# A change to a kernel

A Trainium2 kernel in raw Bass. Each change is traced through the code before it is run; then its result is given, and at the end why.

## The inputs

From the reference program:

~~~python
kernel_name = 'mk_cond_resid_d4_seqx_r2_b9a6c9'
~~~

The reference program's inputs, by name, type and shape:

~~~text
x: float32 [128, 128, 2048]
cond_128: float32 [128, 128]
fside_S_0: float32 [128]
L0_cond_weight: float32 [128, 32, 9]
L0_cond_c_weight: float32 [128, 128]
L1_cond_W0: float32 [128, 128]
L1_cond_b0: float32 [128]
L1_cond_W1: float32 [128, 128]
L1_cond_b1: float32 [128]
L1_cond_W2: float32 [128, 8]
L1_cond_b2: float32 [8]
L1_cond_weight: float32 [8, 128, 128, 1]
L1_cond_bias_k: float32 [8, 128]
L2_cond_W0: float32 [128, 128]
L2_cond_b0: float32 [128]
L2_cond_W1: float32 [128, 128]
L2_cond_b1: float32 [128]
L2_cond_W2: float32 [128, 8]
L2_cond_b2: float32 [8]
L2_cond_weight: float32 [8, 128, 128, 1]
L2_cond_bias_k: float32 [8, 128]
L3_cond_weight: float32 [128, 32, 9]
L3_cond_c_weight: float32 [128, 128]
~~~

## The kernel

This version passes the check below. Parts that the changes do not touch are left out, as marked.

~~~python
import concourse.bass as bass
from concourse import mybir
from contextlib import ExitStack
def cond_resid_kernel(nc: bass.Bass, a, out):
    f32, f32r = mybir.dt.float32, mybir.dt.float32r
    ALU, ACT, AX = mybir.AluOpType, mybir.ActivationFunctionType, mybir.AxisListType
    B, C, L = a["x"].shape
    GROUP = a["W0"].shape[0]
    TAPS = a["W0"].shape[1] // C
    G = C // GROUP
    PH = C // GROUP
    N = L // PH
    BLK = (PH + TAPS - 1) // PH
    HALO = BLK // 2
    K = a["e0"].shape[0]
    KI = K + 1
    DMA = 16
    ODD = 2
    ctx = ExitStack()
    with ctx:
        def sb(name, shape, dt=f32):
            return ctx.enter_context(nc.sbuf_tensor(name, shape, dt))
        def sem(name):
            return ctx.enter_context(nc.semaphore(name))
        x_in = sb("x_in", [C, ODD, L])
        x_ch = sb("x_ch", [C, PH, N])
        x_ph = sb("x_ph", [C, G, N])
        x_hi = sb("x_hi", [C, G, N + 2 * HALO], f32r)
        x_lo = sb("x_lo", [C, G, N + 2 * HALO], f32r)
        x1_ph = sb("x1_ph", [C, G, N])
        x1_ch = sb("x1_ch", [C, PH, N])
        x1_hi = sb("x1_hi", [C, PH, N], f32r)
        x1_lo = sb("x1_lo", [C, PH, N], f32r)
        x3_ch = sb("x3_ch", [C, PH, N])
        x3_ph = sb("x3_ph", [C, G, N])
        x3_hi = sb("x3_hi", [C, G, N + 2 * HALO], f32r)
        x3_lo = sb("x3_lo", [C, G, N + 2 * HALO], f32r)
        x4_ph = sb("x4_ph", [C, G, N])
        x4_ch = sb("x4_ch", [C, PH, N])
        x_out = sb("x_out", [C, ODD, L])
        band = [x_out[:, l, 0:BLK * PH * C].rearrange("r (j g o) -> r j g o", j=BLK * PH, g=G)
                for l in range(2)]
        w_hi = [sb(f"w_hi{l}", [C, BLK, G, C], f32r) for l in range(2)]
        w_lo = [sb(f"w_lo{l}", [C, BLK, G, C], f32r) for l in range(2)]
        expert = [sb(f"expert{l}", [C, KI, C]) for l in range(2)]
        mix = [sb(f"mix{l}", [C, B, KI]) for l in range(2)]
        weighted = sb("weighted", [C, KI, C])
        mixed = [sb(f"mixed{l}", [C, C]) for l in range(2)]
        m_t = sb("m_t", [C, C])
        m_hi = sb("m_hi", [C, C], f32r)
        m_lo = sb("m_lo", [C, C], f32r)
        bias1 = sb("bias1", [C, B])
        bias_l = [sb(f"bias_l{l}", [C, B]) for l in range(2)]
        bias4_ch = sb("bias4_ch", [C, B])
        bias4 = sb("bias4", [C, G, B])
        bias3 = sb("bias3", [C, B])
        carried = sb("carried", [C, B])
# ... lines 58 to 60 left out
        ones = sb("ones", [C, C])
        in_rank = sb("in_rank", [C, GROUP])
        spread_cq = sb("spread_cq", [C, GROUP, PH])
        in_group = sb("in_group", [C, G])
        b2 = sb("b2", [1, 2, K])
        bias_k = sb("bias_k", [K, 2, C])
        top = [sb(f"top{l}", [B, 1]) for l in range(2)]
        total = [sb(f"total{l}", [B, 1]) for l in range(2)]
        share = [sb(f"share{l}", [B, 1]) for l in range(2)]
        att = [sb(f"att{l}", [B, KI]) for l in range(2)]
        att_t = [sb(f"att_t{l}", [K, B]) for l in range(2)]
        att_diag = [t[0:B, :, :].rearrange("p g n -> p (g n)")[:, 0:B * KI] for t in (x1_ch, x4_ch)]
        expert_t = x3_ph[:, :, :].rearrange("p g n -> p (g n)")[:, 0:K * C].rearrange(
            "p (k c) -> p k c", k=K)
        vec_part = x3_ch[:, :, :].rearrange("p q n -> p (q n)")[:, 0:B * K].rearrange(
            "p (b k) -> p b k", k=K)
        spare = x3_ph[:, G // 2:, :].rearrange("p g n -> p (g n)")
        small = spare[:, 0:a["small"].shape[1]]
        columns = iter(range(small.shape[1]))
        def take(width):
            first = [next(columns) for _ in range(width)][0]
            return small[:, first:first + width]
        cond_t, side = take(B), take(1)
        w0, w1, cw, w2, b0, b1 = ([take(width) for l in range(2)] for width in (C, C, C, K, 1, 1))
        spare = x3_ch[:, PH // 2:, :].rearrange("p q n -> p (q n)")
        h1, h2 = ([spare[:, (2 * n + l) * B:(2 * n + l + 1) * B] for l in range(2)] for n in range(2))
        bias4_g = x4_ph[:, 0, 0:G * B].rearrange("p (g b) -> p g b", g=G)
        pair = [ctx.enter_context(nc.psum_tensor(f"pair{n}", [C, 2, N], f32)) for n in range(2)]
        quad = ctx.enter_context(nc.psum_tensor("quad", [C, PH, N], f32))
        bank = [pair[0][:, 0, :], pair[0][:, 1, :], *(quad[:, n, :] for n in range(PH)),
                pair[1][:, 0, :], pair[1][:, 1, :]]
        conv_bank = bank[0:2]
        mid_bank = quad
        m_ps = bank[6][:, 0:C]
        vec_ps = pair[1][:, :, 0:K // 2 * B]
        small_loaded = sem("small_operands_loaded")
        rows_loaded = sem("b2_and_bias_k_loaded")
        experts_loaded = sem("experts_loaded")
        expert_t_loaded = sem("transposed_experts_loaded")
        taps_placed = [sem(f"conv_taps_placed{l}") for l in range(2)]
# ... lines 101 to 133 left out
        x_loaded = [sem(f"x_loaded{n}") for n in range(ODD)]
        x_cut = sem("x_half_cut_in_phases")
        x_moved = sem("x_moved_to_phase_rows")
        x_hi_ready = sem("x_high_ready")
        x_lo_ready = sem("x_low_ready")
        conv1_done = sem("conv1_group_done")
        x1_ready = sem("x1_group_evacuated")
        x1_moved = sem("x1_moved_to_channel_rows")
        mix_ready = sem("mixed_matrices_ready")
        m_done = sem("middle_matrix_in_psum")
        m_ready = sem("middle_matrix_in_sbuf")
        m_split = sem("middle_matrix_split")
        bias3_ready = sem("x3_bias_ready")
        x1_high = sem("x1_phase_high_ready")
        x1_split = sem("x1_phase_split")
        mid_done = sem("middle_phase_done")
        x3_ready = sem("x3_half_evacuated")
        x3_moved = [sem(f"x3_group{g}_moved_to_phase_rows") for g in range(G)]
        x3_high = sem("x3_group_high_ready")
        x3_split = sem("x3_group_split")
        bias4_ready = sem("bias4_ready")
        conv4_done = sem("conv4_group_done")
# ... lines 156 to 159 left out
        ALL_ZEROED = 2 + 4 * 2
        THIRDS = 3
        THIRD = B * KI // THIRDS
        def wait(eng, s, value):
            if not (isinstance(value, int) and value <= 0):
                eng.wait_ge(s, value)
        block = ctx.enter_context(nc.Block())
        @block.sync
        def _(sp):
            def load(b, slot):
                sp.dma_start(x_in[:, slot, :], a["x"][b, :, :]).then_inc(x_loaded[slot], DMA)
            def move_x(b):
                for g in range(G):
                    sp.dma_start(x_ph[:, g, :], x_ch[GROUP * g:GROUP * (g + 1), :, :]
                                 ).then_inc(x_moved, DMA)
            def move_x1(b, g):
                sp.wait_ge(x1_ready, G * b + g + 1)
                sp.dma_start(x1_ch[GROUP * g:GROUP * (g + 1), :, :], x1_ph[:, g, :]
                             ).then_inc(x1_moved, DMA)
            def move_x4(b, g):
                if g == 0:
                    wait(sp, x_joined, 2 * b)
                sp.wait_ge(x4_ready, G * b + g + 1)
                sp.dma_start(x4_ch[GROUP * g:GROUP * (g + 1), :, :], x4_ph[:, g, :]
                             ).then_inc(x4_moved, DMA)
            def store(b, slot):
                sp.dma_start(out[b, :, :], x_out[:, slot, :]).then_inc(x_stored[slot], DMA)
            def move_x3(b):
                sp.wait_ge(x3_ready, 2 * b + 2)
                for g in range(G):
                    sp.dma_start(x3_ph[:, g, :], x3_ch[GROUP * g:GROUP * (g + 1), :, :]
                                 ).then_inc(x3_moved[g], DMA)
            def step(b, slot, whole=True):
                if whole or b >= 1:
                    move_x3(b - 1)
                move_x1(b, 0)
                if whole or b + 1 < B:
                    move_x(b + 1)
                for g in range(1, G):
                    move_x1(b, g)
                if whole or b + 3 < B:
                    load(b + 3, (slot + 3) % ODD)
                for g in range(G):
                    if g == G - 1 and (whole or b >= 2):
                        store(b - 2, slot)
                    if whole or b >= 1:
                        move_x4(b - 1, g)
            def place_taps(l):
                sp.wait_ge(band_zeroed, l + 1)
                taps = a[f"W{l}"].rearrange("c (k g o) -> c k g o", k=TAPS, g=G)
                for p in range(PH):
                    rows, first = slice(p, PH * (GROUP - 1) + p + 1, PH), PH - 1 - p
                    sp.dma_start(band[l][rows, first:first + TAPS, :, :], taps
                                 ).then_inc(taps_placed[l], DMA)
            load(0, 0)
            place_taps(0)
            sp.wait_ge(x_cut, 2)
            move_x(0)
            sp.dma_start(expert_t, a["e0_t"].rearrange("k r c -> r k c")).then_inc(expert_t_loaded, DMA)
            load(1, 1)
            place_taps(1)
# ... lines 221 to 231 left out
            for g in range(1, G):
                move_x4(B - 1, g)
            sp.wait_ge(x_joined, 2 * B)
            store(B - 1, 1)
            for slot in range(ODD):
                sp.wait_ge(x_stored[slot], DMA * B // ODD)
        @block.gpsimd
        def _(pool):
            pool.memset(band[0][:, :, :, :], 0.0).then_inc(band_zeroed, 1)
            pool.memset(ident[:, :], 0.0).then_inc(zeroed, 1)
            pool.memset(ones[:, :], 1.0).then_inc(zeroed, 1)
            for h in (x_hi, x_lo, x3_hi, x3_lo):
                for edge in (h[:, :, 0:HALO], h[:, :, N + HALO:N + 2 * HALO]):
                    pool.memset(edge.bitcast(f32), 0.0).then_inc(zeroed, 1)
            pool.wait_ge(zeroed, ALL_ZEROED)
            pool.affine_select(out=ident[:, :], in_=ident[:, :], compare_op=ALU.not_equal, fill=1.0,
                               base=0, pattern=[[-1, C]], channel_multiplier=1
                               ).then_inc(ident_ready, 1)
            pool.memset(band[1][:, :, :, :], 0.0).then_inc(band_zeroed, 1)
        @block.scalar
        def _(act):
            def cut(b, slot, turn, half):
                if half == 0:
                    act.wait_ge(x_loaded[slot], DMA * (turn + 1))
                    wait(act, x_moved, DMA * G * b)
                phases = slice(half * PH // 2, (half + 1) * PH // 2)
                nc.scalar.copy(x_ch[:, phases, :],
                               x_in[:, slot, :].rearrange("c (n p) -> c p n", p=PH)[:, phases, :]
                               ).then_inc(x_cut, 1)
            def round_x(b):
                act.wait_ge(x_moved, DMA * G * (b + 1))
                wait(act, conv1_done, G * b)
                nc.scalar.copy(x_hi[:, :, HALO:N + HALO], x_ph[:, :, :]).then_inc(x_hi_ready, 1)
            act.dma_start(small, a["small"]).then_inc(small_loaded, DMA)
            act.dma_start(b2[:, :, :], a["b2"]).then_inc(rows_loaded, DMA)
            act.dma_start(bias_k[:, :, :], a["bias_k"]).then_inc(rows_loaded, DMA)
            for l in range(2):
                act.dma_start(expert[l][:, 0:K, :], a[f"e{l}"].rearrange("k r c -> r k c")
                              ).then_inc(experts_loaded, DMA)
            for half in range(2):
                cut(0, 0, 0, half)
            act.wait_ge(small_loaded, DMA)
            for l in range(2):
                act.wait_ge(h1_done, l + 1)
                nc.scalar.activation(h1[l][:, :], bank[l][:, 0:B], ACT.Gelu, bias=b0[l][:, :]
                                     ).then_inc(h1_ready, 1)
            for l in range(2):
                act.wait_ge(h2_done, l + 1)
                nc.scalar.activation(h2[l][:, :], bank[2 + l][:, 0:B], ACT.Gelu, bias=b1[l][:, :]
                                     ).then_inc(h2_ready, 1)
            for l in range(2):
                act.wait_ge(top_ready, l + 1)
                nc.scalar.activation(att[l][:, 0:K], bank[4 + l][0:B, 0:K], ACT.Exp, bias=top[l][:, :],
                                     accum_out=total[l][:, :]).then_inc(exp_ready, 1)
            act.wait_ge(bias4_done, 1)
            nc.scalar.copy(bias4[:, :, :].rearrange("p g b -> p (g b)"), bank[7][:, 0:G * B]
                           ).then_inc(bias4_all, 1)
            round_x(0)
            for l in range(2):
                for n in range(THIRDS):
                    act.wait_ge(mix_done, THIRDS * l + n + 1)
                    nc.scalar.copy(
                        mix[l][:, :, :].rearrange("p b k -> p (b k)")[:, n * THIRD:(n + 1) * THIRD],
                        bank[2 + n][:, 0:THIRD]).then_inc(mix_copied, 1)
            for l in range(2):
                act.wait_ge(bias_l_done, l + 1)
                nc.scalar.copy(bias_l[l][:, :], bank[l][:, 0:B]).then_inc(bias_l_ready, 1)
            def join(b, slot, turn, half):
                if half == 0:
                    act.wait_ge(x4_moved, DMA * G * (b + 1))
                    wait(act, x_stored[slot], DMA * turn)
                phases = slice(half * PH // 2, (half + 1) * PH // 2)
                nc.scalar.copy(x_out[:, slot, :].rearrange("c (n p) -> c p n", p=PH)[:, phases, :],
                               x4_ch[:, phases, :]).then_inc(x_joined, 1)
            def evacuate_x1(b, g):
                if g == 0:
                    wait(act, x1_moved, DMA * G * b)
                act.wait_ge(conv1_done, G * b + g + 1)
                nc.scalar.copy(x1_ph[:, g, :], conv_bank[g % 2]).then_inc(x1_ready, 1)
            def evacuate_x4(b, g):
                if g == 0:
                    act.wait_ge(bias4_ready, b + 1)
                    wait(act, x4_moved, DMA * G * b)
                act.wait_ge(conv4_done, G * b + g + 1)
                nc.scalar.activation(x4_ph[:, g, :], conv_bank[g % 2], ACT.Identity,
                                     bias=bias4_now[:, g:g + 1]).then_inc(x4_ready, 1)
            def evacuate_x3(b):
                act.wait_ge(bias3_ready, b + 1)
                for half in range(2):
                    act.wait_ge(mid_done, PH * b + PH // 2 * (half + 1))
                    phases = slice(half * PH // 2, (half + 1) * PH // 2)
                    nc.scalar.activation(x3_ch[:, phases, :], mid_bank[:, phases, :], ACT.Identity,
                                         bias=bias3_now[:, :]).then_inc(x3_ready, 1)
            def step(b, slot, turn, first=False, last=False):
                evacuate_x1(b, 0)
                if not first:
                    join(b - 2, slot, turn - 1, 0)
                evacuate_x1(b, 1)
                if not first:
                    join(b - 2, slot, turn - 1, 1)
                evacuate_x1(b, 2)
                evacuate_x1(b, 3)
                for g in range(G):
                    if not (isinstance(b, int) and b == 0):
                        evacuate_x4(b - 1, g)
                    if g == 0 and not (last and slot == 1):
                        round_x(b + 1)
                    if not last and g in (1, 2):
                        cut(b + 2, slot, turn + 1, g - 1)
                evacuate_x3(b)
            for half in range(2):
                cut(1, 1, 0, half)
            for b in range(2 * ODD):
                step(b, b % ODD, b // ODD, first=(b < 2))
                if b == 1:
                    act.wait_ge(w_lo_ready, 2 * PH)
            with act.Fori(2, B // ODD - 1) as i:
                for odd in range(ODD):
# ... lines 350 to 359 left out
        def _(dve):
# ... lines 361 to 369 left out
            for l in range(2):
                nc.vector.tensor_copy(expert[l][:, K, :], ident[:, :]).then_inc(eye_ready, 1)
                nc.vector.memset(att[l][:, K:KI], 1.0).then_inc(eye_ready, 1)
            dve.wait_ge(small_loaded, DMA)
            for l, to in enumerate((bias1, bias4_ch)):
# ... lines 375 to 381 left out
            def low_x(b):
                dve.wait_ge(x_hi_ready, b + 1)
                nc.vector.tensor_tensor(x_lo[:, :, HALO:N + HALO], x_ph[:, :, :],
                                        x_hi[:, :, HALO:N + HALO].bitcast(f32), ALU.subtract
                                        ).then_inc(x_lo_ready, 1)
            def add_residual(l):
                dve.wait_ge(taps_placed[l], DMA * PH)
                for q in range(PH):
                    column = band[l][:, PH * HALO + PH - 1 - q, :, :]
                    same = ident[:, :].rearrange("r (o q) -> r q o", q=PH)[:, q, :]
                    nc.vector.tensor_tensor(column, column,
                                            same.unsqueeze(1).broadcast_to([C, G, GROUP]), ALU.add
                                            ).then_inc(band_ready, 1)
            def columns_of(l, q):
                return (band[l][:, PH - 1 - q:PH * (BLK - 1) + PH - q:PH, :, :],
                        *(w[l][:, :, :, :].rearrange("r m g (o q) -> r q m g o", q=PH)[:, q]
                          for w in (w_hi, w_lo)))
            def high_weights(l):
                dve.wait_ge(band_ready, PH * (l + 1))
                for q in range(PH):
                    whole, high, _ = columns_of(l, q)
                    nc.vector.tensor_copy(high, whole).then_inc(w_hi_ready, 1)
            def low_weights(l):
                dve.wait_ge(w_hi_ready, PH * (l + 1))
                for q in range(PH):
                    whole, high, low = columns_of(l, q)
                    nc.vector.tensor_tensor(low, whole, high.bitcast(f32), ALU.subtract
                                            ).then_inc(w_lo_ready, 1)
# ... lines 410 to 428 left out
            for l in range(2):
                dve.wait_ge(att_t_done, l + 1)
                nc.vector.tensor_copy(att_t[l][:, :], bank[l][0:K, 0:B]).then_inc(att_t_ready, 1)
            def carry_bias(l):
                of, to = ((bias1, carried), (carried, bias3))[l]
                dve.wait_ge(vec_done, l + 1)
                for h in range(2):
                    ks = slice(h * K // 2, (h + 1) * K // 2)
                    nc.vector.tensor_tensor(vec_part[:, :, ks], mix[l][:, :, ks],
                                            vec_ps[:, h, :].rearrange("p (k b) -> p b k", b=B),
                                            ALU.mult).then_inc(vec_weighted, 1)
                dve.wait_ge(vec_weighted, 2 * l + 2)
                nc.vector.tensor_reduce(to[:, :], vec_part, AX.X, ALU.add).then_inc(vec_summed, 1)
                dve.wait_ge(vec_summed, 3 * l + 1)
                nc.vector.tensor_tensor(to[:, :], to[:, :], of[:, :], ALU.add).then_inc(vec_summed, 1)
                dve.wait_ge(vec_summed, 3 * l + 2)
                nc.vector.tensor_tensor(to[:, :], to[:, :], bias_l[l][:, :], ALU.add
                                        ).then_inc(vec_summed, 1)
            def weight_experts(b, l):
                wait(dve, mix_ready, 2 * b + l)
                nc.vector.tensor_tensor(weighted[:, :, :], expert[l][:, :, :],
                                        mix[l][:, b, :].unsqueeze(2).broadcast_to([C, KI, C]),
                                        ALU.mult).then_inc(weighted_ready, 1)
            def sum_experts(b, l):
                dve.wait_ge(weighted_ready, 2 * b + l + 1)
                nc.vector.tensor_reduce(mixed[l][:, :], weighted[:, :, :].rearrange("p k c -> p c k"),
                                        AX.X, ALU.add).then_inc(mix_ready, 1)
            def copy_m(b):
                dve.wait_ge(m_done, b + 1)
                nc.vector.tensor_copy(m_t[:, :], m_ps).then_inc(m_ready, 1)
            def high_m(b):
                dve.wait_ge(m_ready, b + 1)
                nc.vector.tensor_copy(m_hi[:, :], m_t[:, :]).then_inc(m_split, 1)
            def low_m(b):
                dve.wait_ge(m_split, 2 * b + 1)
                nc.vector.tensor_tensor(m_lo[:, :], m_t[:, :], m_hi[:, :].bitcast(f32), ALU.subtract
                                        ).then_inc(m_split, 1)
            def set_bias3(b):
                if isinstance(b, int) and b == 0:
                    dve.wait_ge(vec_summed, 6)
                wait(dve, x3_ready, 2 * b)
                nc.vector.tensor_scalar(bias3_now[:, :], bias3[:, bass.ds(b, 1)], 0.0, None, ALU.add
                                        ).then_inc(bias3_ready, 1)
            def split_x1(b):
                dve.wait_ge(x1_moved, DMA * G * (b + 1))
                for q in range(PH + 1):
                    if q < PH:
                        nc.vector.tensor_copy(x1_hi[:, q, :], x1_ch[:, q, :]).then_inc(x1_high, 1)
                    if q >= 1:
                        dve.wait_ge(x1_high, PH * b + q)
                        nc.vector.tensor_tensor(x1_lo[:, q - 1, :], x1_ch[:, q - 1, :],
                                                x1_hi[:, q - 1, :].bitcast(f32), ALU.subtract
                                                ).then_inc(x1_split, 1)
            def split_x3(b):
                for g in range(G + 1):
                    if g < G:
                        dve.wait_ge(x3_moved[g], DMA * (b + 1))
                        nc.vector.tensor_copy(x3_hi[:, g, HALO:N + HALO], x3_ph[:, g, :]
                                              ).then_inc(x3_high, 1)
                    if g >= 1:
                        dve.wait_ge(x3_high, G * b + g)
                        nc.vector.tensor_tensor(x3_lo[:, g - 1, HALO:N + HALO], x3_ph[:, g - 1, :],
                                                x3_hi[:, g - 1, HALO:N + HALO].bitcast(f32),
                                                ALU.subtract).then_inc(x3_split, 1)
            def set_bias4(b):
                wait(dve, x4_ready, G * b)
                nc.vector.tensor_scalar(bias4_now[:, :], bias4[:, :, b], 0.0, None, ALU.add
                                        ).then_inc(bias4_ready, 1)
            def step(b, last=False):
                copy_m(b)
                if not last:
                    weight_experts(b + 1, 0)
                high_m(b)
                if not last:
                    sum_experts(b + 1, 0)
                low_m(b)
                split_x3(b - 1)
                if not last:
                    weight_experts(b + 1, 1)
                set_bias3(b)
                if not last:
                    sum_experts(b + 1, 1)
                split_x1(b)
                if not last:
                    low_x(b + 1)
                set_bias4(b)
            low_x(0)
            dve.wait_ge(mix_copied, 2 * THIRDS)
            dve.wait_ge(bias4_all, 1)
            dve.wait_ge(bias_l_ready, 2)
            dve.wait_ge(experts_loaded, 2 * DMA)
            weight_experts(0, 0)
            carry_bias(0)
            sum_experts(0, 0)
            weight_experts(0, 1)
            sum_experts(0, 1)
            carry_bias(1)
            copy_m(0)
            weight_experts(1, 0)
            high_m(0)
            sum_experts(1, 0)
            low_m(0)
            weight_experts(1, 1)
            sum_experts(1, 1)
            set_bias3(0)
            split_x1(0)
            low_x(1)
            add_residual(1)
            high_weights(1)
            low_weights(1)
            set_bias4(0)
            with dve.Fori(1, B - 1) as b:
                step(b)
            step(B - 1, last=True)
            split_x3(B - 1)
        @block.tensor
        def _(pe):
            pe.wait_ge(small_loaded, DMA)
            for l in range(2):
                nc.tensor.matmul(bank[l][:, 0:B], w0[l][:, :], cond_t[:, :], start=True, stop=True
                                 ).then_inc(h1_done, 1)
            for l in range(2):
                nc.tensor.matmul(bank[6 + l][:, 0:B], cw[l][:, :], cond_t[:, :], start=True, stop=True
                                 ).then_inc(ctx_done, 1)
            for l in range(2):
# ... lines 554 to 558 left out
            for l in range(2):
                pe.wait_ge(h2_ready, l + 1)
                nc.tensor.matmul(bank[4 + l][0:B, 0:K], h2[l][:, :], w2[l][:, :], start=True, stop=False)
                nc.tensor.matmul(bank[4 + l][0:B, 0:K], ones[0:1, 0:B], b2[:, l, :], start=False,
                                 stop=True).then_inc(score_done, 1)
            pe.wait_ge(bias4_g_ready, 1)
            pe.wait_ge(masks_ready, 3)
# ... lines 566 to 583 left out
            for l in range(2):
                pe.wait_ge(att_t_ready, l + 1)
                nc.tensor.matmul(bank[l][:, 0:B], bias_k[:, l, :], att_t[l][:, :], start=True,
                                 stop=True).then_inc(bias_l_done, 1)
            def expert_vectors(l):
                w, vector = ((expert_t, bias1), (expert[1], carried))[l]
                for k in range(K):
                    mm = nc.tensor.matmul(vec_ps[:, k // (K // 2), k % (K // 2) * B:][:, 0:B],
                                          w[:, k, :], vector[:, :], start=True, stop=True)
                mm.then_inc(vec_done, 1)
            def conv(l, g, hi, lo, done):
                for m in range(BLK):
                    for w, x in ((w_hi, hi), (w_hi, lo), (w_lo, hi)):
                        mm = nc.tensor.matmul(conv_bank[g % 2], w[l][:, m, g, :], x[:, g, m:m + N],
                                              start=(m == 0 and x is hi and w is w_hi),
                                              stop=(m == BLK - 1 and w is w_lo))
                mm.then_inc(done, 1)
            def conv1(b, groups=range(G)):
                pe.wait_ge(x_lo_ready, b + 1)
                for g in groups:
                    if g >= 2:
                        pe.wait_ge(x1_ready, G * b + g - 1)
                    elif isinstance(b, int) and b == 1:
                        pe.wait_ge(x1_ready, g + 3)
                    elif not isinstance(b, int) or b >= 2:
                        pe.wait_ge(x4_ready, G * (b - 2) + g + 3)
                    conv(0, g, x_hi, x_lo, conv1_done)
            def conv4(b, after_x4=False):
                for g in range(G):
                    pe.wait_ge(x3_split, G * b + g + 1)
                    if g >= 2:
                        pe.wait_ge(x4_ready, G * b + g - 1)
                    elif after_x4:
                        pe.wait_ge(x4_ready, G * (b - 1) + g + 3)
                    else:
                        pe.wait_ge(x1_ready, G * (b + 1) + g + 3)
                    conv(1, g, x3_hi, x3_lo, conv4_done)
            def middle_matrix(b):
                pe.wait_ge(mix_ready, 2 * b + 2)
                wait(pe, m_ready, b)
                nc.tensor.matmul(m_ps, mixed[0][:, :], mixed[1][:, :], start=True, stop=True
                                 ).then_inc(m_done, 1)
            def middle(b):
                wait(pe, x3_ready, 2 * b)
                pe.wait_ge(m_split, 2 * b + 2)
                for q in range(PH):
                    pe.wait_ge(x1_split, PH * b + q + 1)
                    for m, x in ((m_hi, x1_hi), (m_hi, x1_lo), (m_lo, x1_hi)):
                        mm = nc.tensor.matmul(mid_bank[:, q, :], m[:, :], x[:, q, :],
                                              start=(m is m_hi and x is x1_hi), stop=(m is m_lo))
                    mm.then_inc(mid_done, 1)
            def step(b):
                middle_matrix(b)
                conv1(b)
                conv4(b - 1)
                middle(b)
            pe.wait_ge(bias4_all, 1)
            pe.wait_ge(expert_t_loaded, DMA)
            expert_vectors(0)
            pe.wait_ge(bias_l_ready, 2)
            pe.wait_ge(w_lo_ready, PH)
            conv1(0, range(G // 2))
            pe.wait_ge(vec_summed, 3)
            pe.wait_ge(experts_loaded, 2 * DMA)
            expert_vectors(1)
            conv1(0, range(G // 2, G))
            pe.wait_ge(vec_weighted, 4)
            middle_matrix(0)
            pe.wait_ge(mix_copied, 2 * THIRDS)
            middle(0)
            middle_matrix(1)
            conv1(1)
            pe.wait_ge(w_lo_ready, 2 * PH)
            conv4(0)
            middle(1)
            with pe.Fori(2, B) as b:
                step(b)
            conv4(B - 1, after_x4=True)
def kernel(**inputs):
    import numpy as np
    import concourse.bacc as bacc
    from concourse.bass_utils import run_bass_kernel_spmd
    def grouped(w):
        out_c, in_c, k = w.shape
        return w.reshape(out_c // in_c, in_c, in_c, k).transpose(2, 3, 0, 1).reshape(in_c, -1)
# ... lines 669 to 685 left out
    for name, x in laid.items():
        x = np.ascontiguousarray(x)
        arrays[f"in_{name}"] = x
        args[name] = nc.dram_tensor(f"in_{name}", x.shape, mybir.dt.from_np(x.dtype),
                                    kind="ExternalInput").ap()
    out = nc.dram_tensor("out", v["x"].shape, mybir.dt.from_np(v["x"].dtype),
# ... lines 692 to 695 left out
~~~

## The check

Each version is built for the chip and then run in the instruction-level simulator with its race detector on. The run must end, and the outputs must be finite and agree with the reference within bounds. A version can fail by a data race, a semaphore race, a deadlock, NaN or inf, wrong values, a read of memory that it has not written, or a refusal by the build. The simulator fills memory that was never written with NaN and refuses most reads of bytes that still belong to an earlier tile.

## Change 1, to the kernel above

~~~diff
--- before.py
+++ after.py
@@ -27,10 +27,8 @@
         x_ph = sb("x_ph", [C, G, N])
         x_hi = sb("x_hi", [C, G, N + 2 * HALO], f32r)
         x_lo = sb("x_lo", [C, G, N + 2 * HALO], f32r)
-        x1_ph = sb("x1_ph", [C, G, N])
-        x1_ch = sb("x1_ch", [C, PH, N])
-        x1_hi = sb("x1_hi", [C, PH, N], f32r)
-        x1_lo = sb("x1_lo", [C, PH, N], f32r)
+        x1_hi = sb("x1_hi", [C, G, N], f32r)
+        x1_lo = sb("x1_lo", [C, G, N], f32r)
         x3_ch = sb("x3_ch", [C, PH, N])
         x3_ph = sb("x3_ph", [C, G, N])
         x3_hi = sb("x3_hi", [C, G, N + 2 * HALO], f32r)
@@ -46,9 +44,9 @@
         mix = [sb(f"mix{l}", [C, B, KI]) for l in range(2)]
         weighted = sb("weighted", [C, KI, C])
         mixed = [sb(f"mixed{l}", [C, C]) for l in range(2)]
-        m_t = sb("m_t", [C, C])
-        m_hi = sb("m_hi", [C, C], f32r)
-        m_lo = sb("m_lo", [C, C], f32r)
+        mixed_rows = sb("mixed_rows", [C, G, PH, GROUP])
+        m_hi = sb("m_hi", [C, G, C], f32r)
+        m_lo = sb("m_lo", [C, G, C], f32r)
         bias1 = sb("bias1", [C, B])
         bias_l = [sb(f"bias_l{l}", [C, B]) for l in range(2)]
         bias4_ch = sb("bias4_ch", [C, B])
@@ -69,7 +67,7 @@
         share = [sb(f"share{l}", [B, 1]) for l in range(2)]
         att = [sb(f"att{l}", [B, KI]) for l in range(2)]
         att_t = [sb(f"att_t{l}", [K, B]) for l in range(2)]
-        att_diag = [t[0:B, :, :].rearrange("p g n -> p (g n)")[:, 0:B * KI] for t in (x1_ch, x4_ch)]
+        att_diag = [t[0:B, :, :].rearrange("p g n -> p (g n)")[:, 0:B * KI] for t in (x4_ph, x4_ch)]
         expert_t = x3_ph[:, :, :].rearrange("p g n -> p (g n)")[:, 0:K * C].rearrange(
             "p (k c) -> p k c", k=K)
         vec_part = x3_ch[:, :, :].rearrange("p q n -> p (q n)")[:, 0:B * K].rearrange(
@@ -84,14 +82,14 @@
         w0, w1, cw, w2, b0, b1 = ([take(width) for l in range(2)] for width in (C, C, C, K, 1, 1))
         spare = x3_ch[:, PH // 2:, :].rearrange("p q n -> p (q n)")
         h1, h2 = ([spare[:, (2 * n + l) * B:(2 * n + l + 1) * B] for l in range(2)] for n in range(2))
-        bias4_g = x4_ph[:, 0, 0:G * B].rearrange("p (g b) -> p g b", g=G)
+        bias4_g = x3_ch[:, PH // 2 - 1, 0:G * B].rearrange("p (g b) -> p g b", g=G)
         pair = [ctx.enter_context(nc.psum_tensor(f"pair{n}", [C, 2, N], f32)) for n in range(2)]
         quad = ctx.enter_context(nc.psum_tensor("quad", [C, PH, N], f32))
         bank = [pair[0][:, 0, :], pair[0][:, 1, :], *(quad[:, n, :] for n in range(PH)),
                 pair[1][:, 0, :], pair[1][:, 1, :]]
         conv_bank = bank[0:2]
         mid_bank = quad
-        m_ps = bank[6][:, 0:C]
+        m_ps = bank[6].rearrange("p (g o) -> p g o", g=G)
         vec_ps = pair[1][:, :, 0:K // 2 * B]
         small_loaded = sem("small_operands_loaded")
         rows_loaded = sem("b2_and_bias_k_loaded")
@@ -137,15 +135,13 @@
         x_hi_ready = sem("x_high_ready")
         x_lo_ready = sem("x_low_ready")
         conv1_done = sem("conv1_group_done")
-        x1_ready = sem("x1_group_evacuated")
-        x1_moved = sem("x1_moved_to_channel_rows")
+        x1_high = sem("x1_group_high_ready")
+        x1_split = sem("x1_group_split")
         mix_ready = sem("mixed_matrices_ready")
         m_done = sem("middle_matrix_in_psum")
-        m_ready = sem("middle_matrix_in_sbuf")
+        mixed_spread = sem("mixed_matrix_spread_over_phase_rows")
         m_split = sem("middle_matrix_split")
         bias3_ready = sem("x3_bias_ready")
-        x1_high = sem("x1_phase_high_ready")
-        x1_split = sem("x1_phase_split")
         mid_done = sem("middle_phase_done")
         x3_ready = sem("x3_half_evacuated")
         x3_moved = [sem(f"x3_group{g}_moved_to_phase_rows") for g in range(G)]
@@ -169,13 +165,10 @@
             def load(b, slot):
                 sp.dma_start(x_in[:, slot, :], a["x"][b, :, :]).then_inc(x_loaded[slot], DMA)
             def move_x(b):
+                wait(sp, x_lo_ready, b)
                 for g in range(G):
                     sp.dma_start(x_ph[:, g, :], x_ch[GROUP * g:GROUP * (g + 1), :, :]
                                  ).then_inc(x_moved, DMA)
-            def move_x1(b, g):
-                sp.wait_ge(x1_ready, G * b + g + 1)
-                sp.dma_start(x1_ch[GROUP * g:GROUP * (g + 1), :, :], x1_ph[:, g, :]
-                             ).then_inc(x1_moved, DMA)
             def move_x4(b, g):
                 if g == 0:
                     wait(sp, x_joined, 2 * b)
@@ -192,11 +185,8 @@
             def step(b, slot, whole=True):
                 if whole or b >= 1:
                     move_x3(b - 1)
-                move_x1(b, 0)
                 if whole or b + 1 < B:
                     move_x(b + 1)
-                for g in range(1, G):
-                    move_x1(b, g)
                 if whole or b + 3 < B:
                     load(b + 3, (slot + 3) % ODD)
                 for g in range(G):
@@ -303,11 +293,11 @@
                 phases = slice(half * PH // 2, (half + 1) * PH // 2)
                 nc.scalar.copy(x_out[:, slot, :].rearrange("c (n p) -> c p n", p=PH)[:, phases, :],
                                x4_ch[:, phases, :]).then_inc(x_joined, 1)
-            def evacuate_x1(b, g):
+            def high_x1(b, g):
                 if g == 0:
-                    wait(act, x1_moved, DMA * G * b)
+                    wait(act, mid_done, PH * b)
                 act.wait_ge(conv1_done, G * b + g + 1)
-                nc.scalar.copy(x1_ph[:, g, :], conv_bank[g % 2]).then_inc(x1_ready, 1)
+                nc.scalar.copy(x1_hi[:, g, :], conv_bank[g % 2]).then_inc(x1_high, 1)
             def evacuate_x4(b, g):
                 if g == 0:
                     act.wait_ge(bias4_ready, b + 1)
@@ -323,14 +313,14 @@
                     nc.scalar.activation(x3_ch[:, phases, :], mid_bank[:, phases, :], ACT.Identity,
                                          bias=bias3_now[:, :]).then_inc(x3_ready, 1)
             def step(b, slot, turn, first=False, last=False):
-                evacuate_x1(b, 0)
+                high_x1(b, 0)
                 if not first:
                     join(b - 2, slot, turn - 1, 0)
-                evacuate_x1(b, 1)
+                high_x1(b, 1)
                 if not first:
                     join(b - 2, slot, turn - 1, 1)
-                evacuate_x1(b, 2)
-                evacuate_x1(b, 3)
+                high_x1(b, 2)
+                high_x1(b, 3)
                 for g in range(G):
                     if not (isinstance(b, int) and b == 0):
                         evacuate_x4(b - 1, g)
@@ -392,9 +382,10 @@
                     nc.vector.tensor_tensor(column, column,
                                             same.unsqueeze(1).broadcast_to([C, G, GROUP]), ALU.add
                                             ).then_inc(band_ready, 1)
+            out_rows = ("r m g (q o) -> r q m g o", "r m g (o q) -> r q m g o")
             def columns_of(l, q):
                 return (band[l][:, PH - 1 - q:PH * (BLK - 1) + PH - q:PH, :, :],
-                        *(w[l][:, :, :, :].rearrange("r m g (o q) -> r q m g o", q=PH)[:, q]
+                        *(w[l][:, :, :, :].rearrange(out_rows[l], q=PH)[:, q]
                           for w in (w_hi, w_lo)))
             def high_weights(l):
                 dve.wait_ge(band_ready, PH * (l + 1))
@@ -453,15 +444,18 @@
                 dve.wait_ge(weighted_ready, 2 * b + l + 1)
                 nc.vector.tensor_reduce(mixed[l][:, :], weighted[:, :, :].rearrange("p k c -> p c k"),
                                         AX.X, ALU.add).then_inc(mix_ready, 1)
-            def copy_m(b):
+            def spread_mixed(b):
+                dve.wait_ge(mix_ready, 2 * b + 2)
+                wait(dve, m_done, b)
+                nc.vector.tensor_copy(mixed_rows[:, :, :, :],
+                                      mixed[0][:, :].rearrange("p (g c) -> p g c", g=G).unsqueeze(2)
+                                      .broadcast_to([C, G, PH, GROUP])).then_inc(mixed_spread, 1)
+            def split_m(b):
                 dve.wait_ge(m_done, b + 1)
-                nc.vector.tensor_copy(m_t[:, :], m_ps).then_inc(m_ready, 1)
-            def high_m(b):
-                dve.wait_ge(m_ready, b + 1)
-                nc.vector.tensor_copy(m_hi[:, :], m_t[:, :]).then_inc(m_split, 1)
-            def low_m(b):
+                wait(dve, mid_done, PH * b)
+                nc.vector.tensor_copy(m_hi[:, :, :], m_ps).then_inc(m_split, 1)
                 dve.wait_ge(m_split, 2 * b + 1)
-                nc.vector.tensor_tensor(m_lo[:, :], m_t[:, :], m_hi[:, :].bitcast(f32), ALU.subtract
+                nc.vector.tensor_tensor(m_lo[:, :, :], m_ps, m_hi[:, :, :].bitcast(f32), ALU.subtract
                                         ).then_inc(m_split, 1)
             def set_bias3(b):
                 if isinstance(b, int) and b == 0:
@@ -469,47 +463,45 @@
                 wait(dve, x3_ready, 2 * b)
                 nc.vector.tensor_scalar(bias3_now[:, :], bias3[:, bass.ds(b, 1)], 0.0, None, ALU.add
                                         ).then_inc(bias3_ready, 1)
-            def split_x1(b):
-                dve.wait_ge(x1_moved, DMA * G * (b + 1))
-                for q in range(PH + 1):
-                    if q < PH:
-                        nc.vector.tensor_copy(x1_hi[:, q, :], x1_ch[:, q, :]).then_inc(x1_high, 1)
-                    if q >= 1:
-                        dve.wait_ge(x1_high, PH * b + q)
-                        nc.vector.tensor_tensor(x1_lo[:, q - 1, :], x1_ch[:, q - 1, :],
-                                                x1_hi[:, q - 1, :].bitcast(f32), ALU.subtract
-                                                ).then_inc(x1_split, 1)
-            def split_x3(b):
-                for g in range(G + 1):
-                    if g < G:
-                        dve.wait_ge(x3_moved[g], DMA * (b + 1))
-                        nc.vector.tensor_copy(x3_hi[:, g, HALO:N + HALO], x3_ph[:, g, :]
-                                              ).then_inc(x3_high, 1)
-                    if g >= 1:
-                        dve.wait_ge(x3_high, G * b + g)
-                        nc.vector.tensor_tensor(x3_lo[:, g - 1, HALO:N + HALO], x3_ph[:, g - 1, :],
-                                                x3_hi[:, g - 1, HALO:N + HALO].bitcast(f32),
-                                                ALU.subtract).then_inc(x3_split, 1)
+            def low_x1(b, g):
+                dve.wait_ge(x1_high, G * b + g + 1)
+                nc.vector.tensor_tensor(x1_lo[:, g, :], conv_bank[g % 2], x1_hi[:, g, :].bitcast(f32),
+                                        ALU.subtract).then_inc(x1_split, 1)
+            def high_x3(b, g):
+                dve.wait_ge(x3_moved[g], DMA * (b + 1))
+                nc.vector.tensor_copy(x3_hi[:, g, HALO:N + HALO], x3_ph[:, g, :]).then_inc(x3_high, 1)
+            def low_x3(b, g):
+                dve.wait_ge(x3_high, G * b + g + 1)
+                nc.vector.tensor_tensor(x3_lo[:, g, HALO:N + HALO], x3_ph[:, g, :],
+                                        x3_hi[:, g, HALO:N + HALO].bitcast(f32), ALU.subtract
+                                        ).then_inc(x3_split, 1)
             def set_bias4(b):
                 wait(dve, x4_ready, G * b)
                 nc.vector.tensor_scalar(bias4_now[:, :], bias4[:, :, b], 0.0, None, ALU.add
                                         ).then_inc(bias4_ready, 1)
+            def mix_experts(b):
+                weight_experts(b, 0)
+                sum_experts(b, 0)
+                weight_experts(b, 1)
+                sum_experts(b, 1)
+                spread_mixed(b)
             def step(b, last=False):
-                copy_m(b)
-                if not last:
-                    weight_experts(b + 1, 0)
-                high_m(b)
-                if not last:
-                    sum_experts(b + 1, 0)
-                low_m(b)
-                split_x3(b - 1)
-                if not last:
-                    weight_experts(b + 1, 1)
+                split_m(b)
+                low_x1(b, 0)
+                low_x1(b, 1)
+                high_x3(b - 1, 0)
+                low_x3(b - 1, 0)
+                low_x1(b, 2)
+                high_x3(b - 1, 1)
+                low_x3(b - 1, 1)
+                low_x1(b, 3)
+                high_x3(b - 1, 2)
+                low_x3(b - 1, 2)
+                high_x3(b - 1, 3)
+                low_x3(b - 1, 3)
                 set_bias3(b)
                 if not last:
-                    sum_experts(b + 1, 1)
-                split_x1(b)
-                if not last:
+                    mix_experts(b + 1)
                     low_x(b + 1)
                 set_bias4(b)
             low_x(0)
@@ -523,15 +515,12 @@
             weight_experts(0, 1)
             sum_experts(0, 1)
             carry_bias(1)
-            copy_m(0)
-            weight_experts(1, 0)
-            high_m(0)
-            sum_experts(1, 0)
-            low_m(0)
-            weight_experts(1, 1)
-            sum_experts(1, 1)
+            spread_mixed(0)
+            split_m(0)
+            for g in range(G):
+                low_x1(0, g)
             set_bias3(0)
-            split_x1(0)
+            mix_experts(1)
             low_x(1)
             add_residual(1)
             high_weights(1)
@@ -540,7 +529,9 @@
             with dve.Fori(1, B - 1) as b:
                 step(b)
             step(B - 1, last=True)
-            split_x3(B - 1)
+            for g in range(G):
+                high_x3(B - 1, g)
+                low_x3(B - 1, g)
         @block.tensor
         def _(pe):
             pe.wait_ge(small_loaded, DMA)
@@ -602,9 +593,9 @@
                 pe.wait_ge(x_lo_ready, b + 1)
                 for g in groups:
                     if g >= 2:
-                        pe.wait_ge(x1_ready, G * b + g - 1)
+                        pe.wait_ge(x1_split, G * b + g - 1)
                     elif isinstance(b, int) and b == 1:
-                        pe.wait_ge(x1_ready, g + 3)
+                        pe.wait_ge(x1_split, g + 3)
                     elif not isinstance(b, int) or b >= 2:
                         pe.wait_ge(x4_ready, G * (b - 2) + g + 3)
                     conv(0, g, x_hi, x_lo, conv1_done)
@@ -616,22 +607,29 @@
                     elif after_x4:
                         pe.wait_ge(x4_ready, G * (b - 1) + g + 3)
                     else:
-                        pe.wait_ge(x1_ready, G * (b + 1) + g + 3)
+                        pe.wait_ge(x1_split, G * (b + 1) + g + 3)
                     conv(1, g, x3_hi, x3_lo, conv4_done)
             def middle_matrix(b):
-                pe.wait_ge(mix_ready, 2 * b + 2)
-                wait(pe, m_ready, b)
-                nc.tensor.matmul(m_ps, mixed[0][:, :], mixed[1][:, :], start=True, stop=True
-                                 ).then_inc(m_done, 1)
+                pe.wait_ge(mixed_spread, b + 1)
+                wait(pe, m_split, 2 * b)
+                for g in range(G):
+                    mm = nc.tensor.matmul(m_ps[:, g, :],
+                                          mixed_rows[:, g, :, :].rearrange("i q c -> i (q c)"),
+                                          mixed[1][:, :], start=True, stop=True)
+                mm.then_inc(m_done, 1)
             def middle(b):
                 wait(pe, x3_ready, 2 * b)
                 pe.wait_ge(m_split, 2 * b + 2)
-                for q in range(PH):
-                    pe.wait_ge(x1_split, PH * b + q + 1)
+                pe.wait_ge(x1_split, G * (b + 1))
+                for g in range(G):
                     for m, x in ((m_hi, x1_hi), (m_hi, x1_lo), (m_lo, x1_hi)):
-                        mm = nc.tensor.matmul(mid_bank[:, q, :], m[:, :], x[:, q, :],
-                                              start=(m is m_hi and x is x1_hi), stop=(m is m_lo))
-                    mm.then_inc(mid_done, 1)
+                        for q in range(PH):
+                            rows = slice(GROUP * q, GROUP * (q + 1))
+                            mm = nc.tensor.matmul(mid_bank[:, q, :], m[rows, g, :], x[rows, g, :],
+                                                  start=(g == 0 and m is m_hi and x is x1_hi),
+                                                  stop=(g == G - 1 and m is m_lo))
+                            if g == G - 1 and m is m_lo:
+                                mm.then_inc(mid_done, 1)
             def step(b):
                 middle_matrix(b)
                 conv1(b)
~~~

### Trace

1. Hunks in order.
   - SBUF: `x1_ph`, `x1_ch` and `m_t` go; `x1_hi`/`x1_lo` become [C, G, N]; `m_hi`/`m_lo` become [C, G, C]; `mixed_rows` [C, G, PH, GROUP] is new.
   - Aliases: `att_diag[0]` moves to `x4_ph`; `bias4_g` moves to row `PH // 2 - 1` of `x3_ch`; `m_ps` becomes all of `bank[6]`, viewed as (g o).
   - Semaphores: `x1_ready`, `x1_moved` and `m_ready` go; `mixed_spread` is new; `x1_high` and `x1_split` now count groups.
   - Sync: `move_x` gains a wait on `x_lo_ready`; `move_x1` goes.
   - Scalar: `evacuate_x1` becomes `high_x1`, from `conv_bank` into `x1_hi`.
   - Vector: `out_rows` changes the row order of layer 0; `copy_m`/`high_m`/`low_m` become `spread_mixed` and `split_m`; `low_x1` reads PSUM; `split_x3` is cut into pieces; the prologue and `step` are reordered.
   - Tensor: `conv1`/`conv4` wait on `x1_split`; `middle_matrix` becomes G matmuls; `middle` uses row slices. The prologue calls at the bottom of the tensor block are not in the diff.

2. Space and shapes. `pair` and `quad` give eight banks of N columns, consistent with N = 512, C = 128, G = PH = 4 and GROUP = 32. Removing `x1_ph` and `x1_ch` frees 16 KiB per partition; `mixed_rows` takes 2 KiB and the split matrices grow by 1.5 KiB each. Space shrinks. `m_ps[:, g, :]` has 512/4 = 128 columns, equal to the width of `mixed[1]`.

3. Is the new arithmetic the same product? Layer 0 now lays its output rows as `(q o)`, so `x1_hi[32q:32q+32, g, :]` holds phase q of group g. `middle_matrix` gives row 32q+c of `m_ps[:, g, :]` as the sum over i of `mixed[0][i, 32g+c] * mixed[1][i, :]`, because `mixed_rows` repeats group g over q. `middle` then sums over g and over the 32 rows, which is the old 128-row contraction. The values agree.

4. Are the PSUM flags sound? The four `m_ps` matmuls share bank 6, each with `start=True`. The Trainium skill's page on PSUM says that `first_mm` clears bits and not data, and each of these is a complete single-matmul group. In `middle`, bank 2+q is opened once, by g = 0 with the high parts, and then accumulates 11 more times. Within `middle` only row tile q writes that bank, so the hazard between different row tiles in one bank does not arise among its matmuls. `mid_done` still rises four times per b.

5. Operands. `low_x1` has one PSUM input (`conv_bank`) and one SBUF input; `split_m` has `m_ps` and `m_hi`. Each stays within the limit of one PSUM tensor input for VectorE. Row slices start at 0, 32, 64 and 96 for both matmul operands, which the skill's TensorE page lists as row tile positions. No refusal shows.

6. Is `conv_bank` shared unsafely by ScalarE and VectorE? `high_x1` increments `x1_high` and `low_x1(b, g)` waits for `G * b + g + 1`, so the reads are ordered. TensorE reuses the bank at g = 2 after `x1_split >= 1`, which follows both reads. This place is ordered.

7. Aliases. `bias4_g` sits in phase 1 of `x3_ch`, while `h1`/`h2` start at phase 2. `vec_part` may reach phase 1, but it is written in `carry_bias`, after `dve.wait_ge(bias4_all, 1)`, hence after the matmul that reads `bias4_g`. The lines that write `bias4_g` and `att_diag` are left out; nothing is concluded from them.

8. First trip of the new waits, on VectorE. After `low_x(0)` and its four waits the queue runs `weight_experts(0, 0)`, `carry_bias(0)`, `sum_experts(0, 0)`, `weight_experts(0, 1)`, `sum_experts(0, 1)`, `carry_bias(1)`, `spread_mixed(0)`, `split_m(0)`, then `low_x1(0, g)` for g = 0..3. `spread_mixed(0)` waits for `mix_ready >= 2`, which the two sums give, and its `wait(dve, m_done, 0)` is dropped as zero. `split_m(0)` begins with `dve.wait_ge(m_done, 1)`.

9. First trip on TensorE. The unchanged prologue runs `expert_vectors(0)`, then `conv1(0, range(G // 2))`, so g = 0 and 1 with b = 0. For g < 2 and b = 0 no branch waits, so banks 0 and 1 fill and `conv1_done` becomes 2. It waits for `vec_summed >= 3` (from `carry_bias(0)`), runs `expert_vectors(1)`, which takes `vec_done` to 2, and enters `conv1(0, range(G // 2, G))`. With g = 2 the line is `pe.wait_ge(x1_split, G * b + g - 1)`, that is `x1_split >= 1`. Only after both groups come `pe.wait_ge(vec_weighted, 4)` and `middle_matrix(0)`, which holds the first increment of `m_done`.

10. Can `x1_split` reach 1 before `m_done` does? The only increment of `x1_split` in the printed code is in `low_x1`, and the first call stands after `split_m(0)` on VectorE. The ranges left out inside the vector block lie before `low_x`, between the `eye_ready` lines and the weight helpers, and before the `att_t` loop, all ahead of the definition of `low_x1`. The only increment of `m_done` is `mm.then_inc(m_done, 1)` in `middle_matrix`, first called after `conv1(0, range(G // 2, G))`.

11. Values at the stop. ScalarE performs `high_x1(0, 0)` and `high_x1(0, 1)`, so `x1_high` = 2, then waits in `high_x1(0, 2)` for `conv1_done >= 3`. TensorE waits for `x1_split >= 1` with the value 0. VectorE has finished `carry_bias(1)` and `spread_mixed(0)`, so `mixed_spread` = 1, and waits for `m_done >= 1` with the value 0. Each queue is in order and neither wait can be met. In the old code the g = 2 wait was on `x1_ready`, raised by ScalarE alone, so no such cycle existed.

12. Does the same cycle appear in the loop? In `step(b)` TensorE issues `middle_matrix(b)` before `conv1(b)`, and `split_m(b)` precedes `low_x1(b, 0)`, so `m_done` arrives first. For b = 1 the prologue also has `middle_matrix(1)` before `conv1(1)`. Only the first trip is in the wrong order.

13. Remaining places. `move_x(b)` now waits for `x_lo_ready >= b`, given by `low_x(b - 1)`, so `x_ph` is protected without the removed `move_x1`. `split_m` waits for `mid_done >= PH * b` before rewriting `m_hi`. `high_x1` waits for the same before rewriting `x1_hi`. These hold.

14. Weighing. The arithmetic, bank use and rewrites close. The cycle between `pe.wait_ge(x1_split, 1)` for group 2 and `dve.wait_ge(m_done, 1)` is certain on every schedule and is met in the first sample. No earlier failure was found in the printed lines. The forecast is a deadlock.

Verdict before the run: it deadlocks (chance of passing: 3 in 100).

### Result

The version failed with a data race.

~~~text
RaceCondition: Single-core race (core 0)
WRITE(x_ch) without proper synchronization with prior op READ(x_ch) that updates x_moved_to_phase_rows to 80, but this WRITE only waited on x_moved_to_phase_rows >= 64. The prior op is SDMA packets on HWDGE queue of SP (qSPDynamicHW) engines 0,1,2,3,4,5,6,7,8,9,10,11,12,13,14,15 (#16 on engine 0).
Prior Instruction I-72 :  SP DMACopy wait:S[x_low_ready]>=1 out=[dt.float32@x_ph_set:[[2048, 128], [1, 1], [1, 512]]] in=[dt.float32@x_ch_set:[[2048, 32], [512, 4], [1, 512]]] queue=qSPDynamicHW mode=Copy oob_is_err=True cce_op=AluOpType.bypass single_packet=False ant_dge_precooked=False  update:S[x_moved_to_phase_rows]+=16
Current Instruction I-361 : ACT TensorCopy wait:S[x_moved_to_phase_rows]>=64 out=[dt.float32@x_ch_set:[[2048, 128], [1, 1024]]] in=[dt.float32@x_in_set+2048:[[4096, 128], [1, 2], [4, 512]]]  update:S[x_half_cut_in_phases]++1
~~~

## Trying a fix

The message pairs `move_x(1)`'s first DMA, which reads `x_ch` after `x_low_ready >= 1` and raises `x_moved` to 80, with ScalarE's `cut(1, 1, 0, 0)`, which writes `x_ch` after `x_moved >= 64`. That 64 counts only the four DMAs of `move_x(0)`. The cut should come first, but `move_x` never waits for it. The removed `move_x1(0, 0)` did: `x1_ready >= 1` stood behind both halves of `cut(1)` in ScalarE's queue. Waiting in `move_x(b)` for `x_cut >= 2 * b + 2` names the needed cuts directly, and also orders the following `load(b + 3, ...)` after the cut that reads its slot. Separately, the cycle of steps 8 to 11 is real and remains: `middle_matrix(0)` must precede groups 2 and 3 of `conv1(0)`.

~~~diff
--- before.py
+++ after.py
@@ -166,4 +166,5 @@
                 sp.dma_start(x_in[:, slot, :], a["x"][b, :, :]).then_inc(x_loaded[slot], DMA)
             def move_x(b):
+                sp.wait_ge(x_cut, 2 * b + 2)
                 wait(sp, x_lo_ready, b)
                 for g in range(G):
@@ -645,7 +646,7 @@
             pe.wait_ge(experts_loaded, 2 * DMA)
             expert_vectors(1)
-            conv1(0, range(G // 2, G))
             pe.wait_ge(vec_weighted, 4)
             middle_matrix(0)
+            conv1(0, range(G // 2, G))
             pe.wait_ge(mix_copied, 2 * THIRDS)
             middle(0)
~~~

For b = 1 the new wait needs `x_cut >= 4`, which ScalarE reaches before `high_x1(0, 0)` without needing `move_x(1)`. On TensorE, `middle_matrix(0)` needs `mixed_spread >= 1`, which follows `carry_bias(1)` and no later convolution. `m_done` then releases `split_m(0)`, and `low_x1(0, 0)` releases group 2. The wait for `vec_weighted >= 4` still guards bank 6. The remaining risk is an ordering or numerical fault in left-out lines; a pass is likely. Chance of passing: 84 in 100.

The patched version passed the check.

The run confirms both edits together; neither was tested alone, and the patched version was not run on a chip. The patch cures the race. Past b = 0 in SP's `step`, `move_x3(b - 1)` already implies the new wait. The calls of that `step` stand in left-out lines; this takes them to run in the order of `b`. It gives up no part of the change. "`middle_matrix(0)` must precede groups 2 and 3 of `conv1(0)`" is too strong: `low_x1(0, 0)` and `low_x1(0, 1)` placed before `split_m(0)` would also break the cycle.

## Why change 1 failed

A DMA issued from SP is ordered after ScalarE's write of its source only by a wait that the write must precede. `x_lo_ready >= 1` is raised by `low_x(0)`, whose only wait is for `round_x(0)`, and ScalarE issues that before `cut(1, ...)`. Later trips are covered by `move_x3(b - 1)`, skipped at b = 0.

The Trainium skill's architecture page calls unsynchronised access by independent engines a real hazard; a chip could move sample 0 into `x_ph` as sample 1 (not run).

The trace in hindsight. Step 13 stopped short: "`move_x(b)` now waits for `x_lo_ready >= b` ... so `x_ph` is protected without the removed `move_x1`." That sentence holds for the destination `x_ph`, but the step checked nothing else of the copy. The source `x_ch` was never asked about, nor what the deleted `sp.wait_ge(x1_ready, ...)` had ordered besides its own copy.

Step 14's ranking fails with it. ScalarE reaches `cut(1, ...)` before `high_x1(0, 0)`, and the race is reported there.

The deadlock of steps 8 to 11 still follows from the printed waits, though no run shows it.

To carry over. When a change deletes a queue's wait along with the copy it served, list every later instruction on that queue and ask which sources, as well as destinations, that wait ordered, with the first trip taken separately from the loop.
